# A change to a kernel

A Trainium2 kernel in raw Bass. Each change is traced through the code before it is run; then its result is given, and at the end why.

## The inputs

From the reference program:

~~~python
kernel_name = 'mk_conv_seq_d1_conv_nchw256_r2_398f8d'
_drawn_inputs = setup_inputs
def setup_inputs(seed: int=0):
    np.random.seed(seed)
    _w = jnp.asarray
    def _rec_inputs():
        import jax
        import jax.numpy as jnp
        _gk = jax.random.key(seed)
        x = -0.0002928 + 1 * jax.random.normal(jax.random.fold_in(_gk, 1), (4, 128, 32, 32), jnp.float32)
        return x
    x = _rec_inputs()
    def _L0_conv_setup():
        import jax, jax.numpy as jnp
        import numpy as np
        EPS = 1e-05
        N_GROUPS = 4
        key = jax.random.key(seed)
        ks = jax.random.split(key, 4)
        B, C, H, W = (4, 128, 32, 32)
        x = jax.random.normal(ks[0], (B, C, H, W), dtype=jnp.float32)
        gn_gamma = jnp.ones((C,), dtype=jnp.float32)
        gn_beta = jnp.zeros((C,), dtype=jnp.float32)
        w_qkv = jax.random.normal(ks[1], (3 * C, C), dtype=jnp.float32) / np.sqrt(C)
        b_qkv = jnp.zeros((3 * C,), dtype=jnp.float32)
        w_out = jax.random.normal(ks[2], (C, C), dtype=jnp.float32) / np.sqrt(C)
        b_out = jnp.zeros((C,), dtype=jnp.float32)
        return {'x': x, 'gn_gamma': gn_gamma, 'gn_beta': gn_beta, 'w_qkv': w_qkv, 'b_qkv': b_qkv, 'w_out': w_out, 'b_out': b_out}
    _L0_conv_all = _L0_conv_setup()
    _L0_conv_in = {k: v for k, v in _L0_conv_all.items() if k in ('gn_gamma', 'gn_beta', 'w_qkv', 'b_qkv', 'w_out', 'b_out')}
    del _L0_conv_all
    return {'x': x, 'L0_conv_gn_gamma': _L0_conv_in['gn_gamma'], 'L0_conv_gn_beta': _L0_conv_in['gn_beta'], 'L0_conv_w_qkv': _L0_conv_in['w_qkv'], 'L0_conv_b_qkv': _L0_conv_in['b_qkv'], 'L0_conv_w_out': _L0_conv_in['w_out'], 'L0_conv_b_out': _L0_conv_in['b_out']}
def setup_inputs(seed=0):
    import zlib
    import numpy as np
    out = dict(_drawn_inputs(seed))
    spreads = {'L0_conv_gn_gamma': (1.0, 0.2),
     'L0_conv_gn_beta': (0.0, 0.1),
     'L0_conv_b_qkv': (0.0, 0.1),
     'L0_conv_b_out': (0.0, 0.1)}
    factors = {}
    for name, (base, spread) in spreads.items():
        noise = np.random.default_rng([zlib.crc32(name.encode()), seed]).standard_normal(out[name].shape)
        drawn = base * np.exp(spread * noise) if base else spread * noise
        out[name] = jnp.asarray(drawn.astype(out[name].dtype))
    for name, factor in factors.items():
        out[name] = (out[name] * factor).astype(out[name].dtype)
    return out
~~~

## The kernel

This version passes the check below. Parts that the changes do not touch are left out, as marked.

~~~python
import concourse.bass as bass
from concourse import mybir
from contextlib import ExitStack
def attention_kernel(nc, x, vectors, weights, out):
    fp32 = mybir.dt.float32
    fp32r = mybir.dt.float32r
    ALU = mybir.AluOpType
    ACT = mybir.ActivationFunctionType
    AX = mybir.AxisListType
    BATCHES, C, H, W = x.shape
    N = H * W
    GROUPS = 4
    CG = C // GROUPS
    EPS = 1e-5
    SCALE = float(C) ** -0.5
    HALF = 512
    HALVES = N // HALF
    BLOCKS = N // 128
    QB = HALF // 128
    KT = N // 128
    RING = 4
    FIRST = 128
    SPLIT = 640
    JOBS = 5
    Z0, V0, V1, Z1, V2 = range(JOBS)
    JOB_SLOT = {4: Z0, 5: V0, 6: V1, 7: Z1}
    JOB_BANK = {Z0: 0, V0: 1, V1: 0, Z1: 1}
    V_TILES = {V0: (0, 3), V1: (3, 6), V2: (6, 8)}
    V_NO = {V0: 0, V1: 1, V2: 2}
    VW = C + 2
    SQ = 4
    GROUP = QB * N
    GROUPS_OF_FOUR = BATCHES * HALVES
    SWAPPED = range(1, 6)
    SPLIT_GROUPS = (6, 7)
    HOME = (0, 1, 4, 0, 1, 0)
    HOME_BEFORE = {3: 0, 4: 1, 5: 3}
    SWAP = 16 * SQ * SQ
    MIX = {4: [(0, 1)], 5: [(0, 1)], 6: [(0, 1)], 7: [(0, 1)], 8: [(0, 1)], 9: [(0, 1)], 10: [(0, 2)],
           27: [(5, 2)], 28: [(5, 3)], 29: [(5, 2)], 30: [(5, 1), (6, 3)], 31: [(6, 5)]}
    for group in range(1, 5):
        for k, tiles in enumerate((3, 2, 1, 2) if group % 2 else (1, 2, 3, 2)):
            MIX.setdefault(4 * group + 7 + k, []).append((group, tiles))
    x_v = x.rearrange("b c h w -> b c (h w)")
    out_v = out.rearrange("b c h w -> b c (h w)")
    ctx = ExitStack()
    with ctx:
        def sb(name, shape, dt=fp32):
            return ctx.enter_context(nc.sbuf_tensor(name, shape, dt))
        def ps(name, shape):
            return ctx.enter_context(nc.psum_tensor(name, shape, fp32))
        def sem(name):
            return ctx.enter_context(nc.semaphore(name))
        xs = sb("xs", [C, BATCHES, N])
        vecs = sb("vecs", [C, 6])
        GAMMA, BETA, BQ, BK, BV, BOUT = (vecs[:, i:i + 1] for i in range(6))
        ws = sb("ws", [128, 4, C])
        WQ_T, WK_T, WV, WOUT_T = (ws[:, i, :] for i in range(4))
# ... lines 59 to 71 left out
        out_bias = sb("out_bias", [C, 1])
# ... lines 73 to 85 left out
        v_hi, v_lo = sb("v_hi", [128, KT, C], fp32r), sb("v_lo", [128, KT, C], fp32r)
        key_bias = sb("key_bias", [128, 2, BLOCKS])
        neg_max = sb("neg_max", [128, BLOCKS])
        first_max = sb("first_max", [128, 1])
        row_sum = sb("row_sum", [128, BLOCKS])
        inv_sum = sb("inv_sum", [128, BLOCKS])
        probs = sb("probs", [128, RING, N])
        with nc.sbuf_tensor("crossed", [128, 5, GROUP], fp32) as crossed:
            pass
        sb("home_of_group_5", [128, KT, HALF], fp32r)
        pt_hi_7 = sb("last_turned_head", [128, KT, HALF], fp32r)
        pt_hi_6 = sb("group_6_turned_head", [128, KT, HALF], fp32r)
        pt_lo_7 = sb("last_turned_tail", [128, KT, HALF], fp32r)
        pt_lo_6 = sb("group_6_turned_tail", [128, KT, HALF], fp32r)
        PT_HI, PT_LO = {6: pt_hi_6, 7: pt_hi_7}, {6: pt_lo_6, 7: pt_lo_7}
        result = sb("result", [C, 2, HALF])
        scores = ps("scores", [128, 2, N])
        turned = ps("turned", [128, 2, HALF])
        mixed = ps("mixed", [128, 2, HALF])
        DEV, MINUS_MEAN, VARIANCE = 400, 408, 416
        setup = scores[:, 1, :]
        SET_W, SET_V, SET_OUT, SET_U, SET_S, SET_Z, SET_G = 0, 256, 384, 385, 386, 387, 512
        s_x = [[sem(f"x_loaded_{b}_{h}") for h in range(HALVES if b < 2 else 1)] for b in range(BATCHES)]
        s_w = sem("weights_loaded")
        s_vecs = sem("vectors_loaded")
        s_blank = sem("blank_made")
        s_const = sem("constants_made")
        s_step = sem("dve_step")
# ... lines 114 to 132 left out
        s_y0_lo_rest = sem("first_y_tail_last_piece_ready")
        s_z0 = sem("first_z_pieces_projected")
        s_z0_hi = sem("first_z_head_pieces_ready")
        s_z0_lo = sem("first_z_tail_pieces_ready")
        s_v0 = sem("first_v_projected")
        s_v = sem("v_ready")
        s_v_lo = sem("last_v_tail_ready")
        s_y = sem("y_ready")
        s_y_hi = sem("y_head_ready")
        s_y_lo = sem("y_tail_ready")
        s_pj = sem("projected_ready")
        s_z_hi = sem("z_head_ready")
        s_z_full = sem("z_copied")
# ... lines 146 to 150 left out
        s_exp = sem("exp_ready")
# ... lines 152 to 154 left out
        s_copied = [sem("turned_first_keys_copied"), sem("turned_last_keys_copied")]
        s_turned_hi = sem("turned_heads_ready")
        s_flipped = sem("squares_flipped")
        s_swapped = [sem("squares_swapped_even"), sem("squares_swapped_odd")]
        s_mixed = sem("mixed_tiles_done")
        s_result = sem("result_ready")
        s_biased = sem("result_biased")
        s_stored = [sem("stored_even"), sem("stored_odd")]
        block_ctx = ctx.enter_context(nc.Block())
        def after(b, i, k):
            return (b, i + k) if i + k < BLOCKS else (b + 1, i + k - BLOCKS)
        def job_count(b, job):
            return JOBS * (b - 1) + job + 1
        def swapped(n):
            return n // QB in SWAPPED
        def turns(n):
            return n if n < QB else n - QB * len(SWAPPED)
        def swaps(group):
            return SWAP * len([g for g in SWAPPED if g <= group and g % 2 == group % 2])
        def copy_of_turned(home, n, j):
            return home[:, 4 * j:4 * j + 4, n % QB * 128:(n % QB + 1) * 128]
        def whole_home(group):
            return crossed[:, HOME[group], :].rearrange("p (v q) -> p v q", v=KT)
        def turned_tiles(j):
            return turned[:, j, :].rearrange("p (v q) -> p v q", v=4)
        @block_ctx.sync
        def _(sp):
            sp.dma_start(xs[:, 0, 0:HALF], x_v[0, :, 0:HALF]).then_inc(s_x[0][0], 16)
            sp.dma_start(ws[:, :, :], weights.rearrange("p (t c) -> p t c", t=4)).then_inc(s_w, 16)
            for h in range(HALVES):
                half = slice(h * HALF, (h + 1) * HALF)
                sp.dma_start(xs[:, 1, half], x_v[1, :, half]).then_inc(s_x[1][h], 16)
            for b in range(2, BATCHES):
                sp.dma_start(xs[:, b, :], x_v[b]).then_inc(s_x[b][0], 16)
            def swap(group):
                sp.wait_ge(s_flipped, QB * group)
                if group in HOME_BEFORE:
                    sp.wait_ge(s_mixed, KT * (HOME_BEFORE[group] + 1))
                for k in range(SQ):
                    for g in (0, 2, 1, 3):
                        t = g ^ k
                        sp.dma_start(crossed[32 * t:32 * t + 32, HOME[group], g * N:(g + 1) * N],
                                     crossed[32 * g:32 * g + 32, 2 + group % 2, t * N:(t + 1) * N]
                                     ).then_inc(s_swapped[group % 2], 16)
            def store(group):
                b, g = group // HALVES, group % HALVES
                sp.wait_ge(s_result, group + 1)
                sp.dma_start(out_v[b, :, g * HALF:(g + 1) * HALF], result[:, g, :]).then_inc(s_stored[g], 16)
            swap(1)
            for group in range(2, 6):
                swap(group)
                store(group - 2)
            for group in range(4, GROUPS_OF_FOUR):
                store(group)
            for g in range(HALVES):
                sp.wait_ge(s_stored[g], 16 * BATCHES)
        @block_ctx.gpsimd
        def _(pool):
            pool.memset(ident[:, :], 0.0).then_inc(s_const, 1)
            pool.memset(group_mean[:, :], 0.0).then_inc(s_const, 1)
            pool.memset(minus_half[:, :], -0.5).then_inc(s_const, 1)
            pool.memset(ones[:, :], 1.0).then_inc(s_const, 1)
# ... lines 217 to 222 left out
            pool.wait_ge(s_const, 5 + GROUPS)
            pool.tensor_tensor(centring[:, :], ident[:, :], group_mean[:, :], ALU.subtract).then_inc(s_const, 1)
            pool.tensor_scalar(minus_mean[:, :], group_mean[:, :], -1.0, None, ALU.mult).then_inc(s_const, 1)
            def rstd_of(lo, hi, n):
                pool.wait_ge(s_var_eps, n)
                pool.tensor_tensor(rstd[:, lo:hi], var_eps[:, lo:hi], minus_half[:, lo:hi],
                                   ALU.pow).then_inc(s_rstd, 1)
            def y_tail(b, h):
                half = slice(h * HALF, (h + 1) * HALF)
                pool.wait_ge(s_y, b)
                pool.wait_ge(s_y_hi, b)
                pool.tensor_tensor(y_lo[:, b % 2, half], y[:, b % 2, half], y_hi[:, b % 2, half].bitcast(fp32),
                                   ALU.subtract).then_inc(s_y_lo, 1)
            def z_tail(b, h):
                half = slice(h * HALF, (h + 1) * HALF)
                pool.wait_ge(s_z_full, HALVES * (b - 1) + h + 1)
                pool.tensor_tensor(z_lo[:, b % 2, half], z_full[:, :], z_hi[:, b % 2, half].bitcast(fp32),
                                   ALU.subtract).then_inc(s_z_lo, 1)
            def normalised_input(b):
                pool.wait_ge(s_norm, b + 1)
                if b >= 2:
                    pool.wait_ge(s_pj, job_count(b - 1, Z0))
                pool.tensor_scalar(y[:, b % 2, :], xs[:, b, :], norm_a[:, b:b + 1], norm_b[:, b:b + 1],
                                   ALU.mult, ALU.add).then_inc(s_y, 1)
            def residual(group):
                b, g = group // HALVES, group % HALVES
                pool.wait_ge(s_biased, group + 1)
                pool.tensor_tensor(result[:, g, :], result[:, g, :], xs[:, b, g * HALF:(g + 1) * HALF],
                                   ALU.add).then_inc(s_result, 1)
            def normalise(b, i):
                pool.wait_ge(s_inv, BLOCKS * b + i + 1)
                pool.tensor_scalar(probs[:, i % RING, :], probs[:, i % RING, :], inv_sum[:, i:i + 1], 1.0,
                                   ALU.mult, ALU.mult).then_inc(s_probs, 1)
# ... lines 256 to 264 left out
            pool.tensor_tensor(y_lo[:, 0, rest], y[:, 0, rest], y_hi[:, 0, rest].bitcast(fp32),
                               ALU.subtract).then_inc(s_y0_lo_rest, 1)
            normalise(0, 0)
            rstd_of(1, 2, 2)
# ... lines 269 to 293 left out
        def _(act):
            act.dma_start(xs[:, 0, HALF:N], x_v[0, :, HALF:N]).then_inc(s_x[0][1], 16)
            act.dma_start(vecs[:, :], vectors).then_inc(s_vecs, 16)
            def y_head(b):
                act.wait_ge(s_y, b)
                act.activation(y_hi[:, b % 2, :], y[:, b % 2, :], ACT.Copy).then_inc(s_y_hi, 1)
            def value_copy(b, job, bank):
                lo, hi = V_TILES[job]
                if b == 2:
                    act.wait_ge(s_mixed, KT * (HALVES * (b - 1) - 1) + hi)
                act.activation(v_hi[:, lo:hi, :] if b == BATCHES - 1 else v[:, b % 2, lo:hi, :],
                               bank[:, 0:(hi - lo) * VW].rearrange("p (t c) -> p t c", c=VW)[:, :, 0:C],
                               ACT.Copy).then_inc(s_v, 1)
            def projection_copy(b, job, bank):
                act.wait_ge(s_pj, job_count(b, job))
                if job in V_TILES:
                    value_copy(b, job, bank)
                    return
                half = slice(0, HALF) if job == Z0 else slice(HALF, N)
                act.activation(z_hi[:, b % 2, half], bank, ACT.Identity, bias=z_bias[:, :]).then_inc(s_z_hi, 1)
                h = 0 if job == Z0 else 1
                if h or b >= 2:
                    act.wait_ge(s_z_lo, HALVES * (b - 1) + h)
                act.activation(z_full[:, :], bank, ACT.Identity, bias=z_bias[:, :]).then_inc(s_z_full, 1)
            def exponentials(b, i):
                act.wait_ge(s_max, BLOCKS * b + i + 1)
                freed = BLOCKS * b + i - RING
                if freed >= 0 and swapped(freed):
                    act.wait_ge(s_flipped, freed - QB + 1)
                elif freed >= 0:
                    act.wait_ge(s_turned, 2 * (turns(freed) + 1))
                act.activation(probs[:, i % RING, :], scores[:, i % 2, :], ACT.Exp,
                               bias=neg_max[:, i:i + 1], scale=-1.0, accum_out=row_sum[:, i:i + 1]).then_inc(s_exp, 1)
            def turned_copy(n):
                group = n // QB
                if group == 6:
                    act.wait_ge(s_swapped[0], swaps(4))
                if group == 7:
                    act.wait_ge(s_mixed, KT * 5)
                act.wait_ge(s_turned, 2 * turns(n) + 1)
                if group not in SPLIT_GROUPS:
                    act.activation(copy_of_turned(whole_home(group), n, 0), turned_tiles(0), ACT.Copy).then_inc(s_copied[0], 1)
                    return
                for j in range(2):
                    act.wait_ge(s_turned, 2 * turns(n) + j + 1)
                    act.activation(copy_of_turned(PT_HI[group], n, j), turned_tiles(j),
                                   ACT.Copy).then_inc(s_turned_hi, 1)
            def biased_result(group):
                b, g = group // HALVES, group % HALVES
                act.wait_ge(s_mixed, KT * (group + 1))
                if b >= 1:
                    act.wait_ge(s_stored[g], 16 * b)
                act.activation(result[:, g, :], mixed[:, g, :], ACT.Identity,
                               bias=out_bias[:, :]).then_inc(s_biased, 1)
            act.wait_ge(s_w_turned, 1)
            act.activation(wqk[:, :, :], setup[:, SET_W:SET_W + 2 * C].rearrange("p (t c) -> p t c", c=C),
                           ACT.Copy).then_inc(s_wqk, 1)
            act.wait_ge(s_folded, 1)
            act.activation(fold_hi[:, :], setup[:, SET_G:SET_G + C], ACT.Copy, scale=-SCALE).then_inc(s_fold_hi, 1)
            act.wait_ge(s_norm, 1)
            for piece in (slice(0, FIRST), slice(FIRST, SPLIT)):
                act.activation(y_hi[:, 0, piece], xs[:, 0, piece], ACT.Identity, scale=norm_a[:, 0:1],
                               bias=norm_b[:, 0:1]).then_inc(s_y0_hi, 1)
            act.wait_ge(s_folded, 2)
            act.activation(z_bias[:, :], setup[:, SET_Z:SET_Z + 1], ACT.Copy, scale=-SCALE).then_inc(s_setup, 1)
            act.wait_ge(s_z0, 1)
            act.wait_ge(s_setup, 1)
# ... lines 361 to 367 left out
            def first_values(job, bank):
                act.wait_ge(s_v0, V_NO[job] + 1)
                value_copy(0, job, bank)
            act.wait_ge(s_folded, 2)
            act.activation(wv_out[:, 0:C], setup[:, SET_V:SET_V + C], ACT.Copy).then_inc(s_setup, 1)
            act.activation(wv_out[:, C:C + 1], setup[:, SET_U:SET_U + 1], ACT.Copy, scale=SCALE).then_inc(s_setup, 1)
            act.activation(bias_score[:, :], setup[:, SET_S:SET_S + 1], ACT.Copy, scale=SCALE).then_inc(s_setup, 1)
            act.activation(out_bias[:, :], setup[:, SET_OUT:SET_OUT + 1], ACT.Identity, bias=BOUT).then_inc(s_setup, 1)
            first_values(V0, turned[:, 1, :])
            exponentials(0, 0)
# ... lines 378 to 399 left out
        def _(dve):
            steps_done = [0]
            def step(ins):
                steps_done[0] += 1
                ins.then_inc(s_step, 1)
            def half_stats(b, h):
                dve.wait_ge(s_x[b][h if b < 2 else 0], 16)
                step(dve.bn_stats(stats[:, b * HALVES + h, :], xs[:, b, h * HALF:(h + 1) * HALF]))
            def channel_stats(lo, hi):
                dve.wait_ge(s_step, steps_done[0])
                for b in range(lo, hi):
                    dve.bn_aggr(mean_var[:, b, :], stats[:, b * HALVES:(b + 1) * HALVES, :]
                                .rearrange("p a k -> p (a k)")).then_inc(s_means, 1)
            def channel_spreads(lo, hi, matmuls, sums):
                dve.wait_ge(s_gmean, matmuls)
                dve.wait_ge(s_means, hi)
                for b in range(lo, hi):
                    deviation = sums[:, DEV + b:DEV + b + 1]
                    dve.scalar_tensor_tensor(out=spread[:, b:b + 1], in0=deviation, scalar=deviation,
                                             in1=mean_var[:, b, 1:2], op0=ALU.mult, op1=ALU.add).then_inc(s_spread, 1)
            def variances(lo, hi, n, sums):
                dve.wait_ge(s_gvar, n)
                dve.tensor_scalar(var_eps[:, lo:hi], sums[:, VARIANCE + lo:VARIANCE + hi], EPS, None,
                                  ALU.add).then_inc(s_var_eps, 1)
            def coefficients(lo, hi, n, minus_means):
                dve.wait_ge(s_rstd, n)
                dve.wait_ge(s_gmean, 2 * n)
                step(dve.tensor_scalar(norm_a[:, lo:hi], rstd[:, lo:hi], GAMMA, None, ALU.mult))
                dve.wait_ge(s_step, steps_done[0])
                for b in range(lo, hi):
                    dve.scalar_tensor_tensor(out=norm_b[:, b:b + 1], in0=minus_means[:, b - lo:b - lo + 1],
                                             scalar=norm_a[:, b:b + 1], in1=BETA, op0=ALU.mult,
                                             op1=ALU.add).then_inc(s_norm, 1)
            def value_tiles(job, bank):
                lo, hi = V_TILES[job]
                return bank[:, 0:(hi - lo) * VW].rearrange("p (t c) -> p t c", c=VW)
            def key_biases(b, job, bank):
                lo, hi = V_TILES[job]
                dve.tensor_scalar(key_bias[:, b % 2, lo:hi], value_tiles(job, bank)[:, :, C], bias_score[:, :], None,
                                  ALU.add).then_inc(s_key_bias, 1)
            def projection_vectors(b, job, bank):
                dve.wait_ge(s_v, 3 * b + V_NO[job] + 1)
                if b == BATCHES - 1:
                    lo, hi = V_TILES[job]
                    dve.tensor_tensor(v_lo[:, lo:hi, :], value_tiles(job, bank)[:, :, 0:C],
                                      v_hi[:, lo:hi, :].bitcast(fp32), ALU.subtract).then_inc(s_v_lo, 1)
                key_biases(b, job, bank)
                if job == V1 and b + 1 < BATCHES:
                    channel_spreads(b + 1, b + 2, 2 * (b + 2), bank)
                    dve.tensor_copy(negated_mean[:, b + 1:b + 2],
                                    bank[:, MINUS_MEAN + b + 1:MINUS_MEAN + b + 2]).then_inc(s_negated, 1)
                if job == V2 and b + 1 < BATCHES:
                    variances(b + 1, b + 2, b + 2, bank)
            def first_z_tail(n, bank, lo, hi):
                dve.wait_ge(s_z0_hi, n)
                dve.scalar_tensor_tensor(out=z_lo[:, 0, lo:hi], in0=bank, scalar=z_bias[:, :],
                                         in1=z_hi[:, 0, lo:hi].bitcast(fp32), op0=ALU.add,
                                         op1=ALU.subtract).then_inc(s_z0_lo, 1)
            def maximum(b, i):
                n = BLOCKS * b + i
                if n == 0:
                    dve.wait_ge(s_scores, 1)
                    dve.tensor_reduce(first_max[:, :], scores[:, 0, :], AX.X, ALU.min).then_inc(s_first_max, 1)
                    dve.wait_ge(s_setup, 5)
                    first_key_biases(V0, turned[:, 1, :])
                    dve.wait_ge(s_key_bias, 1)
                    dve.wait_ge(s_first_max, 1)
                    dve.tensor_scalar(neg_max[:, 0:1], first_max[:, :], key_bias[:, 0, 0:1], key_bias[:, 0, 0:1],
                                      ALU.subtract, ALU.add).then_inc(s_max, 1)
                    return
                dve.wait_ge(s_key_bias, 3 * b + min(i // 3, 2) + 1)
                dve.wait_ge(s_scores, n + 1)
                dve.tensor_scalar(scores[:, i % 2, :], scores[:, i % 2, :], key_bias[:, b % 2, i:i + 1], None,
                                  ALU.subtract, ALU.min, accum_out=neg_max[:, i:i + 1]).then_inc(s_max, 1)
            def inverse_sum(b, i):
                dve.wait_ge(s_exp, BLOCKS * b + i + 1)
                dve.reciprocal(inv_sum[:, i:i + 1], row_sum[:, i:i + 1]).then_inc(s_inv, 1)
            def turned_copy(n):
                group = n // QB
                if group not in SPLIT_GROUPS:
                    dve.wait_ge(s_turned, 2 * turns(n) + 2)
                    dve.tensor_copy(copy_of_turned(whole_home(group), n, 1), turned_tiles(1)).then_inc(s_copied[1], 1)
                    return
                if group == 7:
                    dve.wait_ge(s_swapped[1], swaps(5))
                for j in range(2):
                    dve.wait_ge(s_turned_hi, 2 * (turns(n) - QB) + j + 1)
                    dve.tensor_tensor(copy_of_turned(PT_LO[group], n, j), turned_tiles(j),
                                      copy_of_turned(PT_HI[group], n, j).bitcast(fp32), ALU.subtract).then_inc(s_copied[j], 1)
            def flip(n):
                group, u = n // QB, n % QB
                dve.wait_ge(s_probs, n + 1)
                if group > 2:
                    dve.wait_ge(s_swapped[group % 2], swaps(group - 2))
                dve.transpose(crossed[:, 2 + group % 2, :].rearrange("p (tv u c) -> p tv u c", u=QB, c=32)[:, :, u, :],
                              probs[:, n % RING, :].rearrange("p (v t r) -> p t v r", t=SQ, r=32)
                              ).then_inc(s_flipped, 1)
            def results(group):
                b, g = group // HALVES, group % HALVES
                dve.wait_ge(s_mixed, KT * (group + 1))
                dve.wait_ge(s_result, group)
                if b >= 1:
                    dve.wait_ge(s_stored[g], 16 * b)
                dve.scalar_tensor_tensor(out=result[:, g, :], in0=mixed[:, g, :], scalar=out_bias[:, :],
                                         in1=xs[:, b, g * HALF:(g + 1) * HALF], op0=ALU.add,
                                         op1=ALU.add).then_inc(s_result, 1)
            dve.memset(blank[:, :], 0.0).then_inc(s_blank, 1)
            half_stats(0, 0)
            half_stats(0, 1)
            channel_stats(0, 1)
            channel_spreads(0, 1, 1, mixed[:, 1, :])
            variances(0, 1, 1, mixed[:, 1, :])
            half_stats(1, 0)
# ... lines 513 to 516 left out
            dve.tensor_scalar(y[:, 0, pieces[0]], xs[:, 0, pieces[0]], norm_a[:, 0:1], norm_b[:, 0:1],
                              ALU.mult, ALU.add).then_inc(s_y0, 1)
            dve.wait_ge(s_fold_hi, 1)
            dve.scalar_tensor_tensor(out=fold_lo[:, :], in0=setup[:, SET_G:SET_G + C], scalar=-SCALE,
                                     in1=fold_hi[:, :].bitcast(fp32), op0=ALU.mult,
                                     op1=ALU.subtract).then_inc(s_fold_lo, 1)
            dve.wait_ge(s_y0, 1)
            dve.wait_ge(s_y0_hi, 1)
            dve.tensor_tensor(y_lo[:, 0, pieces[0]], y[:, 0, pieces[0]], y_hi[:, 0, pieces[0]].bitcast(fp32),
                              ALU.subtract).then_inc(s_y0_lo, 1)
            dve.tensor_scalar(y[:, 0, pieces[1]], xs[:, 0, pieces[1]], norm_a[:, 0:1], norm_b[:, 0:1],
                              ALU.mult, ALU.add).then_inc(s_y0, 1)
            dve.wait_ge(s_y0, 2)
            dve.wait_ge(s_y0_hi, 2)
            dve.tensor_tensor(y_lo[:, 0, pieces[1]], y[:, 0, pieces[1]], y_hi[:, 0, pieces[1]].bitcast(fp32),
                              ALU.subtract).then_inc(s_y0_lo, 1)
            dve.wait_ge(s_setup, 1)
            first_z_tail(1, mixed[:, 1, 0:FIRST], 0, FIRST)
# ... lines 535 to 537 left out
            def first_key_biases(job, bank):
                dve.wait_ge(s_v, V_NO[job] + 1)
                key_biases(0, job, bank)
            maximum(0, 0)
# ... lines 542 to 570 left out
                        half_stats(b + 2, 0)
                    if ahead[0] < BATCHES and (b > 0 or i >= 3):
                        inverse_sum(*ahead)
                    if 0 < b < BATCHES - 1 and i == 1:
                        dve.wait_ge(s_negated, b)
                        coefficients(b + 1, b + 2, b + 2, negated_mean[:, b + 1:b + 2])
            results(GROUPS_OF_FOUR - 2)
            results(GROUPS_OF_FOUR - 1)
        @block_ctx.tensor
        def _(pe):
            def group_means(lo, hi, sums, minus_means):
                pe.wait_ge(s_means, hi)
                pe.matmul(sums[:, DEV + lo:DEV + hi], centring[:, :], mean_var[:, lo:hi, 0],
                          start=True, stop=True).then_inc(s_gmean, 1)
                pe.matmul(minus_means[:, MINUS_MEAN + lo:MINUS_MEAN + hi], minus_mean[:, :],
                          mean_var[:, lo:hi, 0], start=True, stop=True).then_inc(s_gmean, 1)
            def group_variances(lo, hi, sums):
                pe.wait_ge(s_spread, hi)
                pe.matmul(sums[:, VARIANCE + lo:VARIANCE + hi], group_mean[:, :], spread[:, lo:hi],
                          start=True, stop=True).then_inc(s_gvar, 1)
            def values(b, job, bank):
                lo, hi = V_TILES[job]
                for t in range(lo, hi):
                    mm = pe.matmul(bank[:, (t - lo) * VW:(t - lo) * VW + C + 1], y[:, b % 2, t * 128:(t + 1) * 128],
                                   wv_out[:, 0:C + 1], start=True, stop=True)
                return mm
            def projection(b, job, bank):
                if job == Z0 and b == 1:
                    pe.wait_ge(s_copied[0], QB)
                elif job == Z0:
                    pe.wait_ge(s_negated, b - 1)
                elif job == V0 and b == 1:
                    pe.wait_ge(s_copied[1], QB)
                elif job == V0:
                    pe.wait_ge(s_z_full, HALVES * (b - 1))
                elif job == V1:
                    pe.wait_ge(s_z_full, HALVES * (b - 1) + 1)
                elif job == Z1:
                    pe.wait_ge(s_key_bias, 3 * b + 1)
                elif b == 1:
                    pe.wait_ge(s_key_bias, 3)
                else:
                    pe.wait_ge(s_biased, HALVES * (b - 1))
                if job in V_TILES:
                    pe.wait_ge(s_y, b)
                    if job == V1 and b + 1 < BATCHES:
                        group_means(b + 1, b + 2, bank, bank)
                    if job == V2 and b + 1 < BATCHES:
                        group_variances(b + 1, b + 2, bank)
                    mm = values(b, job, bank)
                else:
                    half = slice(0, HALF) if job == Z0 else slice(HALF, N)
                    pe.wait_ge(s_y_lo, HALVES * (b - 1) + (1 if job == Z0 else 2))
                    pe.wait_ge(s_y_hi, b)
                    pe.matmul(bank, fold_hi[:, :], y_hi[:, b % 2, half], start=True, stop=False)
                    pe.matmul(bank, fold_hi[:, :], y_lo[:, b % 2, half], start=False, stop=False)
                    mm = pe.matmul(bank, fold_lo[:, :], y_hi[:, b % 2, half], start=False, stop=True)
                mm.then_inc(s_pj, 1)
            halves = [slice(h * HALF, (h + 1) * HALF) for h in range(HALVES)]
            def block_scores(b, i):
                n = BLOCKS * b + i
                if b > 0 and i == 0:
                    pe.wait_ge(s_z_lo, HALVES * (b - 1) + 1)
                    pe.wait_ge(s_y_lo, HALVES * b)
                if b > 0 and i == QB:
                    pe.wait_ge(s_z_lo, HALVES * b)
                if b == 0 and i == QB:
                    pe.wait_ge(s_z0_lo, 3)
                if n >= 2:
                    pe.wait_ge(s_exp, n - 1)
                query = slice(i * 128, (i + 1) * 128)
                to = [scores[:, i % 2, half] for half in halves]
# ... lines 643 to 645 left out
                for h in range(HALVES):
                    mm = pe.matmul(to[h], z_lo[:, b % 2, query], y_hi[:, b % 2, halves[h]], start=False, stop=True)
                mm.then_inc(s_scores, 1)
            def turn(n):
                pe.wait_ge(s_probs, n + 1)
                for j in range(2):
                    if n > 0:
                        pe.wait_ge(s_copied[j], turns(n))
                    if n == 3 * BLOCKS and j == 0:
                        pe.wait_ge(s_key_bias, 3 * BATCHES - 1)
                    if n == 3 * BLOCKS and j == 1:
                        pe.wait_ge(s_z_full, HALVES * (BATCHES - 1))
                    for k in range(4):
                        key = (j * 4 + k) * 128
                        mm = pe.transpose(turned[:, j, k * 128:(k + 1) * 128],
                                          probs[:, n % RING, key:key + 128], ident[:, :])
                    mm.then_inc(s_turned, 1)
            tiles_mixed = [0] * GROUPS_OF_FOUR
            def mix(group, count):
                b, g = group // HALVES, group % HALVES
                bank = mixed[:, g, :]
                for k in range(tiles_mixed[group], tiles_mixed[group] + count):
                    if k == 0:
                        if group >= 2:
                            pe.wait_ge(s_biased, group - 1)
                        if group == 0:
                            pe.wait_ge(s_key_bias, 3)
                        elif g == 1 and b + 1 < BATCHES:
                            pe.wait_ge(s_key_bias, 3 * (b + 2))
                            if b + 2 < BATCHES:
                                pe.wait_ge(s_var_eps, b + 3)
                        pe.wait_ge(s_v, 3 * (b + 1))
                        if group in SPLIT_GROUPS:
                            pe.wait_ge(s_v_lo, 3)
                        if group in SWAPPED:
                            pe.wait_ge(s_swapped[g], swaps(group))
                    if k % 4 == 0 and group not in SWAPPED:
                        pe.wait_ge(s_copied[k // 4], turns(QB * group) + QB)
                    first, final = k == 0, k == KT - 1
                    if group in SPLIT_GROUPS:
                        head, tail = PT_HI[group][:, k, :], PT_LO[group][:, k, :]
                        pe.matmul(bank, v_hi[:, k, :], head, start=first, stop=False)
                        pe.matmul(bank, v_hi[:, k, :], tail, start=False, stop=False)
                        mm = pe.matmul(bank, v_lo[:, k, :], head, start=False, stop=final)
                    elif group in SWAPPED:
                        at = crossed[:, HOME[group], :].rearrange("p (g v u c) -> p v u g c", g=SQ, v=KT, u=QB)[:, k, :, :, :]
                        mm = pe.matmul(bank, v[:, b % 2, k, :], at, start=first, stop=final)
                    else:
                        mm = pe.matmul(bank, v[:, b % 2, k, :], whole_home(group)[:, k, :], start=first, stop=final)
                    mm.then_inc(s_mixed, 1)
                tiles_mixed[group] += count
            def keep_warm(count):
                for _ in range(count):
                    pe.matmul(scores[:, 0, 0:128], blank[:, :], blank[:, :], start=True, stop=True)
            pe.wait_ge(s_blank, 1)
            keep_warm(10)
            pe.wait_ge(s_const, 7 + GROUPS)
            pe.wait_ge(s_w, 16)
# ... lines 704 to 726 left out
            pe.wait_ge(s_y0_lo, 1)
            pe.matmul(mixed[:, 1, first], fold_hi[:, :], y_lo[:, 0, first], start=False, stop=True).then_inc(s_z0, 1)
            pe.wait_ge(s_y0_hi, 2)
            pe.matmul(turned[:, 0, left], fold_hi[:, :], y_hi[:, 0, left], start=True, stop=False)
# ... lines 731 to 742 left out
            pe.wait_ge(s_y0_lo_rest, 1)
            pe.matmul(to[1], z_hi[:, 0, first], y_lo[:, 0, halves[1]], start=False, stop=True).then_inc(s_scores, 1)
            group_means(1, 2, mixed[:, 0, :], mixed[:, 0, :])
            pe.wait_ge(s_setup, 5)
# ... lines 747 to 751 left out
            pe.matmul(mixed[:, 1, :], fold_hi[:, :], y_lo[:, 0, halves[1]], start=False, stop=False)
            pe.matmul(mixed[:, 1, :], fold_lo[:, :], y_hi[:, 0, halves[1]], start=False, stop=True).then_inc(s_z0, 1)
            pe.wait_ge(s_y0_rest, 1)
            for b in range(BATCHES):
# ... lines 756 to 770 left out
                    if i == 0 and b > 0:
                        projection(b, V2, mixed[:, 1, :])
                    if i in JOB_SLOT and not last:
                        projection(b + 1, JOB_SLOT[i], turned[:, JOB_BANK[JOB_SLOT[i]], :])
                    for group, count in MIX.get(BLOCKS * b + i, []):
                        mix(group, count)
            mix(GROUPS_OF_FOUR - 1, KT)
_N = 'L0_conv_'
def kernel(**inputs):
    import numpy as _np
    import concourse.bacc as _bacc
    from concourse import mybir as _mybir
    from concourse.bass_utils import run_bass_kernel_spmd as _run
    x = _np.ascontiguousarray(inputs['x'])
    c = x.shape[1]
    wq, wk, wv = _np.asarray(inputs[_N + 'w_qkv']).reshape(3, c, c)
    bq, bk, bv = _np.asarray(inputs[_N + 'b_qkv']).reshape(3, c)
    vectors = _np.ascontiguousarray(_np.stack(
        [inputs[_N + 'gn_gamma'], inputs[_N + 'gn_beta'], bq, bk, bv, inputs[_N + 'b_out']], axis=1))
    weights = _np.ascontiguousarray(_np.concatenate(
        [wq.T, wk.T, wv, _np.asarray(inputs[_N + 'w_out']).T], axis=1))
    nc = _bacc.Bacc("TRN2", target_bir_lowering=False, num_devices=1)
    arrays, args = {}, []
    for name, a in (("x", x), ("vectors", vectors), ("weights", weights)):
        arrays[f"in_{name}_dram"] = a
        args.append(nc.dram_tensor(f"in_{name}_dram", a.shape, _mybir.dt.from_np(a.dtype), kind="ExternalInput").ap())
    args.append(nc.dram_tensor("out_0_dram", x.shape, _mybir.dt.float32, kind="ExternalOutput").ap())
    attention_kernel(nc, *args)
    r = _run(nc, [arrays], core_ids=[0])
    return r.results[0]["out_0_dram"]
~~~

## The check

Each version is built for the chip and then run in the instruction-level simulator with its race detector on. The run must end, and the outputs must be finite and agree with the reference within bounds. A version can fail by a data race, a semaphore race, a deadlock, NaN or inf, wrong values, a read of memory that it has not written, or a refusal by the build. The simulator fills memory that was never written with NaN and refuses most reads of bytes that still belong to an earlier tile.

## Change 1, to the kernel above

~~~diff
--- before.py
+++ after.py
@@ -15,6 +15,7 @@
     SCALE = float(C) ** -0.5
     HALF = 512
     HALVES = N // HALF
+    QUARTER = HALF // 2
     BLOCKS = N // 128
     QB = HALF // 128
     KT = N // 128
@@ -31,14 +32,14 @@
     SQ = 4
     GROUP = QB * N
     GROUPS_OF_FOUR = BATCHES * HALVES
-    SWAPPED = range(1, 6)
-    SPLIT_GROUPS = (6, 7)
-    HOME = (0, 1, 4, 0, 1, 0)
-    HOME_BEFORE = {3: 0, 4: 1, 5: 3}
+    SWAPPED = range(1, 7)
+    LAST = GROUPS_OF_FOUR - 1
+    HOME = (0, 1, 4, 0, 1, 4, 0)
+    HOME_BEFORE = {3: 0, 4: 1, 5: 2, 6: 3}
     SWAP = 16 * SQ * SQ
-    MIX = {4: [(0, 1)], 5: [(0, 1)], 6: [(0, 1)], 7: [(0, 1)], 8: [(0, 1)], 9: [(0, 1)], 10: [(0, 2)],
-           27: [(5, 2)], 28: [(5, 3)], 29: [(5, 2)], 30: [(5, 1), (6, 3)], 31: [(6, 5)]}
-    for group in range(1, 5):
+    MIX = {n: [(0, 1)] for n in range(4, 10)}
+    MIX[10] = [(0, 2)]
+    for group in range(1, 6):
         for k, tiles in enumerate((3, 2, 1, 2) if group % 2 else (1, 2, 3, 2)):
             MIX.setdefault(4 * group + 7 + k, []).append((group, tiles))
     x_v = x.rearrange("b c h w -> b c (h w)")
@@ -92,18 +93,18 @@
         probs = sb("probs", [128, RING, N])
         with nc.sbuf_tensor("crossed", [128, 5, GROUP], fp32) as crossed:
             pass
+        sb("home_of_group_6", [128, KT, HALF], fp32r)
+        pt_hi = sb("last_turned_head", [128, KT, HALF], fp32r)
+        sb("flipped_squares_of_group_6", [128, KT, HALF], fp32r)
+        pt_lo = sb("last_turned_tail", [128, KT, HALF], fp32r)
         sb("home_of_group_5", [128, KT, HALF], fp32r)
-        pt_hi_7 = sb("last_turned_head", [128, KT, HALF], fp32r)
-        pt_hi_6 = sb("group_6_turned_head", [128, KT, HALF], fp32r)
-        pt_lo_7 = sb("last_turned_tail", [128, KT, HALF], fp32r)
-        pt_lo_6 = sb("group_6_turned_tail", [128, KT, HALF], fp32r)
-        PT_HI, PT_LO = {6: pt_hi_6, 7: pt_hi_7}, {6: pt_lo_6, 7: pt_lo_7}
         result = sb("result", [C, 2, HALF])
         scores = ps("scores", [128, 2, N])
         turned = ps("turned", [128, 2, HALF])
         mixed = ps("mixed", [128, 2, HALF])
         DEV, MINUS_MEAN, VARIANCE = 400, 408, 416
         setup = scores[:, 1, :]
+        last_banks = [scores[:, 0, 0:QUARTER], mixed[:, 1, 0:QUARTER]]
         SET_W, SET_V, SET_OUT, SET_U, SET_S, SET_Z, SET_G = 0, 256, 384, 385, 386, 387, 512
         s_x = [[sem(f"x_loaded_{b}_{h}") for h in range(HALVES if b < 2 else 1)] for b in range(BATCHES)]
         s_w = sem("weights_loaded")
@@ -136,6 +137,7 @@
         s_z0_lo = sem("first_z_tail_pieces_ready")
         s_v0 = sem("first_v_projected")
         s_v = sem("v_ready")
+        s_v_hi = sem("last_v_head_ready")
         s_v_lo = sem("last_v_tail_ready")
         s_y = sem("y_ready")
         s_y_hi = sem("y_head_ready")
@@ -201,13 +203,17 @@
                 sp.wait_ge(s_result, group + 1)
                 sp.dma_start(out_v[b, :, g * HALF:(g + 1) * HALF], result[:, g, :]).then_inc(s_stored[g], 16)
             swap(1)
-            for group in range(2, 6):
+            for group in range(2, 7):
                 swap(group)
                 store(group - 2)
-            for group in range(4, GROUPS_OF_FOUR):
+            for group in range(5, LAST):
                 store(group)
-            for g in range(HALVES):
-                sp.wait_ge(s_stored[g], 16 * BATCHES)
+            for h in range(2):
+                sp.wait_ge(s_result, LAST + 1 + h)
+                sp.dma_start(out_v[BATCHES - 1, :, HALF + h * QUARTER:HALF + (h + 1) * QUARTER],
+                             result[:, 1, h * QUARTER:(h + 1) * QUARTER]).then_inc(s_stored[1], 16)
+            sp.wait_ge(s_stored[0], 16 * BATCHES)
+            sp.wait_ge(s_stored[1], 16 * (BATCHES + 1))
         @block_ctx.gpsimd
         def _(pool):
             pool.memset(ident[:, :], 0.0).then_inc(s_const, 1)
@@ -299,11 +305,12 @@
                 act.activation(y_hi[:, b % 2, :], y[:, b % 2, :], ACT.Copy).then_inc(s_y_hi, 1)
             def value_copy(b, job, bank):
                 lo, hi = V_TILES[job]
-                if b == 2:
+                if b >= 2:
                     act.wait_ge(s_mixed, KT * (HALVES * (b - 1) - 1) + hi)
-                act.activation(v_hi[:, lo:hi, :] if b == BATCHES - 1 else v[:, b % 2, lo:hi, :],
-                               bank[:, 0:(hi - lo) * VW].rearrange("p (t c) -> p t c", c=VW)[:, :, 0:C],
-                               ACT.Copy).then_inc(s_v, 1)
+                tiles = bank[:, 0:(hi - lo) * VW].rearrange("p (t c) -> p t c", c=VW)[:, :, 0:C]
+                if b == BATCHES - 1:
+                    act.activation(v_hi[:, lo:hi, :], tiles, ACT.Copy).then_inc(s_v_hi, 1)
+                act.activation(v[:, b % 2, lo:hi, :], tiles, ACT.Copy).then_inc(s_v, 1)
             def projection_copy(b, job, bank):
                 act.wait_ge(s_pj, job_count(b, job))
                 if job in V_TILES:
@@ -326,18 +333,15 @@
                                bias=neg_max[:, i:i + 1], scale=-1.0, accum_out=row_sum[:, i:i + 1]).then_inc(s_exp, 1)
             def turned_copy(n):
                 group = n // QB
-                if group == 6:
-                    act.wait_ge(s_swapped[0], swaps(4))
-                if group == 7:
+                if group == LAST:
                     act.wait_ge(s_mixed, KT * 5)
                 act.wait_ge(s_turned, 2 * turns(n) + 1)
-                if group not in SPLIT_GROUPS:
+                if group != LAST:
                     act.activation(copy_of_turned(whole_home(group), n, 0), turned_tiles(0), ACT.Copy).then_inc(s_copied[0], 1)
                     return
                 for j in range(2):
                     act.wait_ge(s_turned, 2 * turns(n) + j + 1)
-                    act.activation(copy_of_turned(PT_HI[group], n, j), turned_tiles(j),
-                                   ACT.Copy).then_inc(s_turned_hi, 1)
+                    act.activation(copy_of_turned(pt_hi, n, j), turned_tiles(j), ACT.Copy).then_inc(s_turned_hi, 1)
             def biased_result(group):
                 b, g = group // HALVES, group % HALVES
                 act.wait_ge(s_mixed, KT * (group + 1))
@@ -441,6 +445,7 @@
                 dve.wait_ge(s_v, 3 * b + V_NO[job] + 1)
                 if b == BATCHES - 1:
                     lo, hi = V_TILES[job]
+                    dve.wait_ge(s_v_hi, V_NO[job] + 1)
                     dve.tensor_tensor(v_lo[:, lo:hi, :], value_tiles(job, bank)[:, :, 0:C],
                                       v_hi[:, lo:hi, :].bitcast(fp32), ALU.subtract).then_inc(s_v_lo, 1)
                 key_biases(b, job, bank)
@@ -476,16 +481,15 @@
                 dve.reciprocal(inv_sum[:, i:i + 1], row_sum[:, i:i + 1]).then_inc(s_inv, 1)
             def turned_copy(n):
                 group = n // QB
-                if group not in SPLIT_GROUPS:
+                if group != LAST:
                     dve.wait_ge(s_turned, 2 * turns(n) + 2)
                     dve.tensor_copy(copy_of_turned(whole_home(group), n, 1), turned_tiles(1)).then_inc(s_copied[1], 1)
                     return
-                if group == 7:
-                    dve.wait_ge(s_swapped[1], swaps(5))
+                dve.wait_ge(s_swapped[1], swaps(5))
                 for j in range(2):
                     dve.wait_ge(s_turned_hi, 2 * (turns(n) - QB) + j + 1)
-                    dve.tensor_tensor(copy_of_turned(PT_LO[group], n, j), turned_tiles(j),
-                                      copy_of_turned(PT_HI[group], n, j).bitcast(fp32), ALU.subtract).then_inc(s_copied[j], 1)
+                    dve.tensor_tensor(copy_of_turned(pt_lo, n, j), turned_tiles(j),
+                                      copy_of_turned(pt_hi, n, j).bitcast(fp32), ALU.subtract).then_inc(s_copied[j], 1)
             def flip(n):
                 group, u = n // QB, n % QB
                 dve.wait_ge(s_probs, n + 1)
@@ -503,6 +507,14 @@
                 dve.scalar_tensor_tensor(out=result[:, g, :], in0=mixed[:, g, :], scalar=out_bias[:, :],
                                          in1=xs[:, b, g * HALF:(g + 1) * HALF], op0=ALU.add,
                                          op1=ALU.add).then_inc(s_result, 1)
+            def last_results(h):
+                part = slice(h * QUARTER, (h + 1) * QUARTER)
+                dve.wait_ge(s_mixed, KT * (LAST + 1 + h))
+                if h == 0:
+                    dve.wait_ge(s_stored[1], 16 * (BATCHES - 1))
+                dve.scalar_tensor_tensor(out=result[:, 1, part], in0=last_banks[h], scalar=out_bias[:, :],
+                                         in1=xs[:, BATCHES - 1, HALF + h * QUARTER:HALF + (h + 1) * QUARTER],
+                                         op0=ALU.add, op1=ALU.add).then_inc(s_result, 1)
             dve.memset(blank[:, :], 0.0).then_inc(s_blank, 1)
             half_stats(0, 0)
             half_stats(0, 1)
@@ -574,8 +586,9 @@
                     if 0 < b < BATCHES - 1 and i == 1:
                         dve.wait_ge(s_negated, b)
                         coefficients(b + 1, b + 2, b + 2, negated_mean[:, b + 1:b + 2])
-            results(GROUPS_OF_FOUR - 2)
-            results(GROUPS_OF_FOUR - 1)
+            results(LAST - 1)
+            for h in range(2):
+                last_results(h)
         @block_ctx.tensor
         def _(pe):
             def group_means(lo, hi, sums, minus_means):
@@ -651,9 +664,9 @@
                 for j in range(2):
                     if n > 0:
                         pe.wait_ge(s_copied[j], turns(n))
-                    if n == 3 * BLOCKS and j == 0:
+                    if n == QB * LAST and j == 0:
                         pe.wait_ge(s_key_bias, 3 * BATCHES - 1)
-                    if n == 3 * BLOCKS and j == 1:
+                    if n == QB * LAST and j == 1:
                         pe.wait_ge(s_z_full, HALVES * (BATCHES - 1))
                     for k in range(4):
                         key = (j * 4 + k) * 128
@@ -675,25 +688,35 @@
                             if b + 2 < BATCHES:
                                 pe.wait_ge(s_var_eps, b + 3)
                         pe.wait_ge(s_v, 3 * (b + 1))
-                        if group in SPLIT_GROUPS:
-                            pe.wait_ge(s_v_lo, 3)
                         if group in SWAPPED:
                             pe.wait_ge(s_swapped[g], swaps(group))
                     if k % 4 == 0 and group not in SWAPPED:
                         pe.wait_ge(s_copied[k // 4], turns(QB * group) + QB)
                     first, final = k == 0, k == KT - 1
-                    if group in SPLIT_GROUPS:
-                        head, tail = PT_HI[group][:, k, :], PT_LO[group][:, k, :]
-                        pe.matmul(bank, v_hi[:, k, :], head, start=first, stop=False)
-                        pe.matmul(bank, v_hi[:, k, :], tail, start=False, stop=False)
-                        mm = pe.matmul(bank, v_lo[:, k, :], head, start=False, stop=final)
-                    elif group in SWAPPED:
+                    if group in SWAPPED:
                         at = crossed[:, HOME[group], :].rearrange("p (g v u c) -> p v u g c", g=SQ, v=KT, u=QB)[:, k, :, :, :]
                         mm = pe.matmul(bank, v[:, b % 2, k, :], at, start=first, stop=final)
                     else:
                         mm = pe.matmul(bank, v[:, b % 2, k, :], whole_home(group)[:, k, :], start=first, stop=final)
                     mm.then_inc(s_mixed, 1)
                 tiles_mixed[group] += count
+            def mix_last(h):
+                part = slice(h * QUARTER, (h + 1) * QUARTER)
+                bank = last_banks[h]
+                if h == 0:
+                    pe.wait_ge(s_exp, BLOCKS * BATCHES - 1)
+                    pe.wait_ge(s_v_hi, 3)
+                    pe.wait_ge(s_v_lo, 3)
+                else:
+                    pe.wait_ge(s_biased, LAST - 1)
+                for k in range(KT):
+                    if k % 4 == 0:
+                        pe.wait_ge(s_copied[k // 4], QB + 2 * (h + 1))
+                    head, tail = pt_hi[:, k, part], pt_lo[:, k, part]
+                    pe.matmul(bank, v_hi[:, k, :], head, start=k == 0, stop=False)
+                    pe.matmul(bank, v_hi[:, k, :], tail, start=False, stop=False)
+                    pe.matmul(bank, v_lo[:, k, :], head, start=False,
+                              stop=k == KT - 1).then_inc(s_mixed, 1)
             def keep_warm(count):
                 for _ in range(count):
                     pe.matmul(scores[:, 0, 0:128], blank[:, :], blank[:, :], start=True, stop=True)
@@ -774,7 +797,9 @@
                         projection(b + 1, JOB_SLOT[i], turned[:, JOB_BANK[JOB_SLOT[i]], :])
                     for group, count in MIX.get(BLOCKS * b + i, []):
                         mix(group, count)
-            mix(GROUPS_OF_FOUR - 1, KT)
+            mix(LAST - 1, KT)
+            for h in range(2):
+                mix_last(h)
 _N = 'L0_conv_'
 def kernel(**inputs):
     import numpy as _np
~~~

### Trace

1. The diff, hunk by hunk.
 - Constants: `QUARTER` = 256; `SWAPPED` = 1..6; `LAST` = 7; `HOME` gains group 6 at 0 and moves group 5 to 4; `HOME_BEFORE` = {3:0, 4:1, 5:2, 6:3}; `MIX` loses its hand-placed entries from 27 on and the loop covers groups 1..5.
 - SBUF: the five 16 KiB tiles laid over `crossed` are renamed; `pt_hi` is slot 1, `pt_lo` slot 3.
 - PSUM: `last_banks` = first 256 columns of `scores[:, 0]` and of `mixed[:, 1]`.
 - Semaphore `s_v_hi` is new.
 - sync: swap(6), stores 0..4 in the loop, 5..6 after, then two quarter stores.
 - `value_copy`: batch 3 writes `v_hi` and also `v[:, 1]`; the `s_mixed` wait covers b=3.
 - ScalarE and VectorE `turned_copy`: group 6 path gone.
 - `projection_vectors`: waits `s_v_hi`.
 - `last_results`, `mix_last`: group 7 in two halves of queries.
 - `turn`: special waits move from n=24 to n=28.

2. Space. `crossed` is [128, 5, 4096] fp32, 16 KiB per slot, 80 KiB; the five replacements are 8·512·4 = 16 KiB each. The total is the same. Only `crossed`'s names move: slot 0 `home_of_group_6`, 1 `pt_hi`, 2 flip buffer of even groups, 3 `pt_lo` and flip buffer of odd groups, 4 home of groups 2 and 5. No growth.

3. Turn counts. `turns(n)` subtracts 4·6 = 24 for n ≥ 4: n=28 gives 4, n=31 gives 7. `s_copied[j]` reaches 4 after group 0 and 8 after group 7. `turn(28)` waits `s_copied[j]` ≥ 4: met. `s_turned_hi`: VectorE waits 2·(turns−4)+j+1 = 1..8; ScalarE increments two per n: matches. `mix_last(h)` waits `s_copied[j]` ≥ 4+2(h+1) = 6, then 8: blocks 28, 29 are columns 0..255, which is part 0. This closes.

4. Who flips and who turns group 6? `swapped(n)` uses `SWAPPED`, so n=24..27 follow the flip path in any caller that uses it. The callers' loop lines are partly left out (756 to 770, 542 to 570, 378 to 399). Their constants may be literal, but the diff leaves them unchanged. `exponentials` at n=28..31 has freed 24..27: waits `s_flipped` ≥ freed−3 = 21..24. Flips number 24 over groups 1..6. Good.

5. flip(6): even, writes slot 2, waits `s_swapped[0]` ≥ swaps(4) = 512 (groups 2 and 4). Flip of group 5 writes slot 3 after swaps(3) = 512 on odd. swap(6) waits `s_flipped` ≥ 24 and `HOME_BEFORE[6]` = 3: `s_mixed` ≥ 32, group 3 done; slot 0 last held group 3. swap(5) writes slot 4, last read by group 2: `s_mixed` ≥ 24. swap(4) writes slot 1 after group 1. Homes close. Slot 4 was also read by nothing else.

6. `pt_hi` (slot 1) holds group 4's home; ScalarE waits `s_mixed` ≥ 40, groups 0..4 done in order. `pt_lo` (slot 3) is read by swap(5); VectorE waits `s_swapped[1]` ≥ swaps(5) = 768. Flip(5)'s own VectorE writes precede those DMAs. Is `s_mixed` really in group order? MIX by index: group 4 starts at 23..26, group 5 at 27..30 with (3,2,1,2); group 3 at 19..22. Total order holds, and `s_mixed` is one increment per tile, 8 per group; group 6 runs after the loop by `mix(LAST-1, KT)`.

7. Does anything wait for more mixing than is issued? `turned_copy(28)` on ScalarE needs `s_mixed` ≥ 40, met after index 26. Group 5 at index 27 waits `s_swapped[1]` ≥ 768, which needs the flips of n=20..23. swap(5) on sync stands behind store(2), which needs `s_result` ≥ 3, group 2 done at index 18. swap(6) follows store(3) (`s_result` ≥ 4). Then store(4) needs `s_result` ≥ 5. No cycle: swap(6) needs `s_flipped` 24 (n=27), before group 7's turns end.

8. Result counts. `store` order 0..4, 5, 6, then quarters wait `s_result` ≥ 8 and 9. `s_result` increments: groups 0..5 by residual or results, group 6 by `results(6)`, and two from `last_results`. `results(6)` waits `s_result` ≥ 6, so six results come before it; whether group 5 goes through `biased_result` and `residual` rests on left-out loops. The old code called `results` for 6 and 7 at the end, with `biased_result` through 5 implied by `s_result` ≥ 6.
 Does the unseen caller place group 5's `biased_result` at a fixed position? Old group 5 finished at index 30, the new also at 30 (7+4·5+3 = 30). The same end, so a position-based caller still fits.
 `s_stored[1]`: groups 1, 3, 5 give 48, two quarters give 80 = 16·5. `s_stored[0]` = 64. `last_results(0)` waits 48: full for groups 1, 3, 5, since the quarters cannot be issued before it. `results(6)` waits `s_stored[0]` ≥ 48: groups 0, 2, 4. Group 5's residual writes `result[:, 1]`, and store(5) reads it, ordered by 48.

9. Are the quarter results ordered between each other? `last_results(1)` waits only `s_mixed` ≥ 72 and follows h=0 on VectorE; disjoint bytes, and the wait for 48 came earlier in the same queue. `s_result` passing 8 then 9: increments come from one engine in order after `results(6)`. Is the 7th count from `results(6)`? It precedes `last_results` in the queue. Closed.
 `s_mixed` ≥ 64 and 72: mix groups 0..6 give 56, `mix_last` 8 each: 64, 72. `results(6)` waits 56. Match.

10. PSUM banks. `scores[:, 0]` is two banks; 256 fp32 = 1 KiB within one. Last users: `scores[:, i%2]` for n=30 (i=6), read by VectorE maximum and ScalarE exp. `mix_last(0)` waits `s_exp` ≥ 31, covering n=30; maximum(30) precedes exp through `s_max`. n=31 uses `scores[:, 1]`, other banks. `keep_warm` writes are at the start. Good.
 `mixed[:, 1]`: last holder group 5, read by `biased_result(5)`; `mix_last(1)` waits `s_biased` ≥ 6. That is groups 0..5. Group 6 in `mixed[:, 0]` waits `s_biased` ≥ 5, group 4. `results(6)` reads bank `mixed[:, 0]` while TensorE writes the other banks. Good. Each `start` is on k==0, one open group per bank.

11. Is bank `mixed[:, 1]` also used by `projection(3, V2, mixed[:, 1, :])` at i=0, b=3 (n=24)? It waits `s_biased` ≥ 4 (group 3). Its readers are ScalarE copies to `v_hi` and `v`, and VectorE `v_lo` and `key_biases`. Group 5's mix (g=1, b=2, k=0) waits `s_key_bias` ≥ 3·4 = 12: every reader on VectorE through V2. ScalarE's second copy: `s_v` follows both in queue, and VectorE waits `s_v` ≥ 12 before the subtract and the key bias. Closed.

12. The new wait in `value_copy`, b=3: `s_mixed` ≥ 8·3+hi: V0 27, V1 30, V2 32. `v[:, 1, 0:3]` was last read by batch 1, groups 2 and 3; group 3 tile 2 gives 24+3 = 27. Correct for overwriting. Deadlock question: V0 of b=3 is projected at b=2, i=5, index 21. Group 3 is issued at 19: 3, 20: 2, 21: 1, 22: 2, so 27 is reached at index 19 and 30 at index 21, 32 at 22. V1 is projected at i=6 (22), V2 at 24. The copies follow with no dependence on later TensorE work. Group 3 at 19 waits `s_key_bias` ≥ 3·(1+2) = 9 for b=1, that is batch 2's, and `s_swapped[1]` ≥ 512. All precede. For b=2 the wait was 8+hi, the same shape, group 1 at indices 11..14.
 Group 3 waits for flips 12..15 and swap(3), whose DMAs could be late; ScalarE then blocks at V0's copy. Does swap(3) need ScalarE? It needs probs 12..15 and `s_mixed` ≥ 8; exponentials for 15 stand before index 21 in ScalarE's queue if the loop runs in index order (lines left out). swap(3) also sits behind store(0) and needs `s_result` ≥ 1. No back edge seen.

13. TensorE order at index 27: group 5 tiles wait on `s_key_bias` 12. Key bias 12 needs V2's copies, with `s_mixed` ≥ 32. Met at index 22. `maximum` at i=6, 7 (n=30, 31) needs it likewise. No cycle. Semaphore V2 for `turn(28)`: it waits `s_key_bias` ≥ 11 (V0, V1 in `turned` banks read) and `s_z_full` ≥ 6. `turned` bank 0 held Z0, V1; bank 1 V0, Z1. V1's key bias is count 11; Z1's `z_full` is 6. Bank 0's readers on ScalarE end before. Bank 1's VectorE reader of V0 precedes count 11. Good.

14. Projections into `turned` for batch 3 at b=2: Z0 waits `s_negated` ≥ 2, as before. In the old kernel group 6 turned from n=24; now `turned` is idle there. V0/Z1 untouched.

15. Batch 3 values: group 6 reads `v[:, 1, k]` after `s_v` ≥ 12; `v`'s dtype is in left-out lines. Group 6 uses single-product `v`·probs as groups 1..5 did. Precision: if `v` is fp32 the matmul is exact; `crossed` is fp32 and the same pairing passes for groups 1..5. `v` has two slots, index 3%2 = 1, as `v[:, b % 2]` was used with b=1. No shape change. Reader conflict: group 4 and 5 read `v[:, 0]`.

16. VectorE `v_lo` now waits `s_v` ≥ 10..12 and `s_v_hi` ≥ 1..3: both written by ScalarE. ScalarE reading `tiles` for `v` while VectorE reads the same bank? `s_v` is incremented on the second copy, so VectorE starts after. `s_v_hi` is incremented earlier on the same engine. Closed.

17. The 32-bit matmul to the new banks: `pt_hi[:, k, part]` is [128, 256] fp32r, `v_hi` [128, 128] fp32r, same types as before. `pt_hi`'s fp32r view aliases `crossed` fp32 memory; tiles are written by ScalarE and VectorE before reads, as `s_copied` requires.
 Does `s_copied[0]` ≥ 6 cover `pt_hi`, written by ScalarE? VectorE waits `s_turned_hi` then subtracts, so the copy follows the head. `s_copied[0]`: group 0's own increments come from ScalarE and for group 7 from VectorE: the wait `turn(28)` ≥ 4 for j=0 is met by ScalarE's four only, and VectorE's come after. Closed; the old version had the same split at n=24.

18. `turned` overwrite: turn(29) waits `s_copied[j]` ≥ 5, VectorE's subtract done, after ScalarE's head copy. Good. probs ring: turns(28..31) read slots 0..3, no later writers.
 `s_stored` double increment: both quarter DMAs in flight on `s_stored[1]`; the only wait is 80, the full sum. Earlier `s_stored[1]` waits (16·b ≤ 48) are passed before. `swap` DMAs share a semaphore and are awaited at full sums: `s_swapped[0]` ≥ 768 for group 6, where flip(6) demands 512 before swap(6) begins, so no mixed counts. Group 4's swap, total 512, is issued after flip(4), which waits 256.

19. Slot 2 reuse: flip(6) after swap(4) landed. Slot 0 `HOME[0]` group 0, then 3, then 6: swap(6) writes after 32. Slot 4 group 5 read at 27..30, no later writer. `crossed` slot 1: `pt_hi` writes after 40. Closed.

20. Weighing. Every printed count closes: `s_mixed` 72, `s_result` 9, `s_stored` 64 and 80, `s_copied` 8, `s_flipped` 24. The riskiest new access is the batch 3 overwrite of `v[:, 1]`, closed by the widened `if b >= 2` wait; second is `mix_last(0)` into `scores[:, 0]`, closed by `pe.wait_ge(s_exp, BLOCKS * BATCHES - 1)`. Residual risk lies in the left-out loops that place flips, turned copies and `biased_result`. The forecast is that the version passes.

Verdict before the run: it passes the check (chance of passing: 81 in 100).

### Result

The version passed the check. It also gave the right result on a Trainium2 chip.

## Why change 1 passed

A near version failed with a data race:

~~~text
PsumBankConflict: PSUM bank conflict (core 0): DVE READ(mixed) and the earlier PE WRITE(mixed) both use PSUM bank 7, partitions 0-31, and nothing orders them: the earlier instruction is PE instruction #449 and engine DVE is only synchronized with PE instructions through #429.
Prior Instruction I-1560 :  PE Matmult out=[dt.float32@mixed_set+768:[[1024, 128], [1, 256]]] in=[dt.float32r@last_turned_tail_set+3328:[[4096, 128], [1, 256]], dt.float32r@v_hi_set+768:[[1024, 128], [1, 128]]] start_tensor_calc=False stop_tensor_calc=False tile_size=(128, 128) tile_position=(0, 0) 
[cut]
~~~

From that version to this one:

~~~diff
--- before.py
+++ after.py
@@ -105,4 +105,5 @@
         DEV, MINUS_MEAN, VARIANCE = 400, 408, 416
         setup = scores[:, 1, :]
+        last_banks = [scores[:, 0, 0:QUARTER], mixed[:, 1, 0:QUARTER]]
         SET_W, SET_V, SET_OUT, SET_U, SET_S, SET_Z, SET_G = 0, 256, 384, 385, 386, 387, 512
         s_x = [[sem(f"x_loaded_{b}_{h}") for h in range(HALVES if b < 2 else 1)] for b in range(BATCHES)]
@@ -512,5 +513,5 @@
                 if h == 0:
                     dve.wait_ge(s_stored[1], 16 * (BATCHES - 1))
-                dve.scalar_tensor_tensor(out=result[:, 1, part], in0=mixed[:, 1, part], scalar=out_bias[:, :],
+                dve.scalar_tensor_tensor(out=result[:, 1, part], in0=last_banks[h], scalar=out_bias[:, :],
                                          in1=xs[:, BATCHES - 1, HALF + h * QUARTER:HALF + (h + 1) * QUARTER],
                                          op0=ALU.add, op1=ALU.add).then_inc(s_result, 1)
@@ -702,15 +703,18 @@
             def mix_last(h):
                 part = slice(h * QUARTER, (h + 1) * QUARTER)
+                bank = last_banks[h]
                 if h == 0:
-                    pe.wait_ge(s_biased, LAST - 1)
+                    pe.wait_ge(s_exp, BLOCKS * BATCHES - 1)
                     pe.wait_ge(s_v_hi, 3)
                     pe.wait_ge(s_v_lo, 3)
+                else:
+                    pe.wait_ge(s_biased, LAST - 1)
                 for k in range(KT):
                     if k % 4 == 0:
                         pe.wait_ge(s_copied[k // 4], QB + 2 * (h + 1))
                     head, tail = pt_hi[:, k, part], pt_lo[:, k, part]
-                    pe.matmul(mixed[:, 1, part], v_hi[:, k, :], head, start=k == 0, stop=False)
-                    pe.matmul(mixed[:, 1, part], v_hi[:, k, :], tail, start=False, stop=False)
-                    pe.matmul(mixed[:, 1, part], v_lo[:, k, :], head, start=False,
+                    pe.matmul(bank, v_hi[:, k, :], head, start=k == 0, stop=False)
+                    pe.matmul(bank, v_hi[:, k, :], tail, start=False, stop=False)
+                    pe.matmul(bank, v_lo[:, k, :], head, start=False,
                               stop=k == KT - 1).then_inc(s_mixed, 1)
             def keep_warm(count):
~~~

The place most easily broken is the tail. `last_results(0)` reads PSUM on VectorE while TensorE runs `mix_last(1)`, because its wait `dve.wait_ge(s_mixed, KT * (LAST + 1 + h))` asks for 64 and covers only the first half's tiles. What keeps this right is `last_banks = [scores[:, 0, 0:QUARTER], mixed[:, 1, 0:QUARTER]]`: the two halves lie in different banks. `last_results(1)` waits for 72, all tiles.

In the near version both halves were `mixed[:, 1, part]`, one bank. Its message gives a PE write at `mixed_set+768`, which is 512 + 256: the second half, tile 6, since `last_turned_tail_set+3328` is 6·512 + 256. VectorE was synchronized through #429; #449 is the 20th matmul after it, six tiles of three plus two, which fits #429 being the last of `mix_last(0)`. The reading instruction is cut off, so it is likely `last_results(0)`.

Disjoint columns do not help: the Trainium skill's PSUM page makes the unit bank × quadrant, and the message applies the same rule. The page measured such a pair as a hardware error; no chip run of the near version is shown.

The first half's new bank is freed by `pe.wait_ge(s_exp, BLOCKS * BATCHES - 1)`, 31, past n=30's reads; the second's by `s_biased` ≥ 6.

The trace in hindsight. The forecast was right. Step 10 decided it: it placed the halves in `scores[:, 0]` and `mixed[:, 1]` and closed each bank's earlier users with `s_exp` ≥ 31 and `s_biased` ≥ 6. It never paired `last_results(0)`'s read with `mix_last(1)`'s writes, though; step 9 compared the two halves only by "disjoint bytes" of the result. Step 20 named the `v[:, 1]` overwrite as riskiest, so the reason for two banks stayed unstated.

Steps 4, 8 and 12 rested on left-out loops, and step 15 on the unprinted dtype of `v`. The pass settles, for these inputs, the order those loops give and group 6's single-product precision.

To carry over. When an accumulation is split so that one half is read out while the other is still being computed, check that the halves lie in different PSUM banks or quadrants, since disjoint columns of one bank × quadrant still collide. Check too that each half's bank is free of its earlier readers before the first matmul.
